# A change to a kernel

A Trainium2 kernel in Tile for eight cores. Each change is traced through the code before it is run; then its result is given, and at the end why.

## The inputs

From the reference program:

~~~python
kernel_name = 'mk_adaln_ffn_d1_seqx_r4_7fd389'
~~~

The reference program's inputs, by name, type and shape, before any split over the cores:

~~~text
x: bfloat16 [16, 256, 512]
cond_2048: bfloat16 [16, 512]
L0_cond_Wq: bfloat16 [256, 256]
L0_cond_Wk: bfloat16 [256, 256]
L0_cond_Wv: bfloat16 [256, 256]
L0_cond_b: bfloat16 [1]
L0_ffn_w_gate_up: bfloat16 [4096, 512]
L0_ffn_w_proj: bfloat16 [512, 2048]
~~~

## The kernel

This version passes the check below.

~~~python
import concourse.tile as tile
import concourse.bass as bass
from concourse import mybir
from concourse.masks import make_identity
BF = mybir.dt.bfloat16
F32 = mybir.dt.float32
I32 = mybir.dt.int32
U16 = mybir.dt.uint16
AF = mybir.ActivationFunctionType
ALU = mybir.AluOpType
AX = mybir.AxisListType
GROUP = [list(range(8))]
EPS = 1.1920928955078125e-07
SAFE = 64.0
def input_shard_spec():
    c = ("core_a", "core_b", "hbm")
    return {
        "x": (c, None, None),
        "cond_2048": (c, None),
        "L0_ffn_w_gate_up": (c, None),
        "L0_ffn_w_proj": (None, c),
    }
def kernel(tc, ins, outs):
    nc = tc.nc
    out = outs[0]
    x, cond = ins["x"], ins["cond_2048"]
    with tc.sbuf_pool(name="cs", bufs=1) as cs, \
         tc.sbuf_pool(name="wk", bufs=2) as wk, \
         tc.psum_pool(name="ps3", bufs=1) as ps3, \
         tc.psum_pool(name="ps1", bufs=2) as ps1, \
         tc.psum_pool(name="psV", bufs=1) as psV, \
         tc.psum_pool(name="psG", bufs=2) as psG, \
         tc.manual_schedule():
        wqkv = cs.tile([128, 3, 2, 256], BF, name="wqkv")
        xt = cs.tile([128, 4, 512], BF, name="xt")
        wg = cs.tile([128, 3072], BF, name="wg")
        mrow = cs.tile([8, 128], BF, name="mrow")
        xr = x[:, :, :].rearrange("b (k p) t -> p b k t", p=128)
        def load_w(i, n):
            nc.sync.dma_start(out=wqkv[:, i], in_=ins[n][:, :].rearrange("(a p) c -> p a c", p=128))
        wsrc = ins["L0_ffn_w_gate_up"][:, :].rearrange("(a p) d -> p a d", p=128)
        wdst = wg[:, 0:2048].rearrange("p (a d) -> p a d", a=4)
        load_w(0, "L0_cond_Wq")
        load_w(1, "L0_cond_Wk")
        nc.sync.dma_start(out=xt[:, 0:2], in_=xr[:, 0])
        nc.sync.dma_start(out=wdst, in_=wsrc)
        load_w(2, "L0_cond_Wv")
        nc.sync.dma_start(out=mrow[:], in_=cond[:, :].rearrange("b (k p) -> (b k) p", p=128))
        nc.sync.dma_start(out=xt[:, 2:4], in_=xr[:, 1])
        nc.sync.dma_start(out=wg[:, 2048:3072].rearrange("p (a d) -> p a d", a=4),
                          in_=ins["L0_ffn_w_proj"][:, :].rearrange("(a p) d -> p a d", p=128))
        warm = cs.tile([128, 512], BF, name="warm")
        nc.vector.memset(warm[:], 0.0)
        one = cs.tile([128, 1], F32, name="one")
        nc.vector.memset(one[:], 1.0)
        ones_bf = cs.tile([128, 1], BF, name="ones_bf")
        nc.vector.memset(ones_bf[:], 1.0)
        mhalf = cs.tile([128, 1], F32, name="mhalf")
        nc.vector.memset(mhalf[:], -0.5)
        tdum = cs.tile([128, 1], F32, name="tdum")
        nc.scalar.activation(tdum[:], one[:], AF.Exp)
        ident = cs.tile([128, 128], BF, name="ident")
        make_identity(nc, ident[:])
        pidx = cs.tile([128, 1], I32, name="pidx")
        nc.gpsimd.iota(pidx[:], pattern=[[0, 1]], base=0, channel_multiplier=1)
        jidx = cs.tile([128, 128], I32, name="jidx")
        nc.gpsimd.iota(jidx[:], pattern=[[1, 128]], base=0, channel_multiplier=0)
        ph = cs.tile([128, 1], I32, name="ph")
        nc.vector.tensor_scalar(ph[:], pidx[:], 4, None, op0=ALU.arith_shift_right)
        par = cs.tile([128, 1], I32, name="par")
        nc.vector.tensor_scalar(par[:], ph[:], 1, None, op0=ALU.bitwise_and)
        jh = cs.tile([128, 128], I32, name="jh")
        nc.vector.tensor_scalar(jh[:], jidx[:], 4, None, op0=ALU.arith_shift_right)
        phf = cs.tile([128, 1], F32, name="phf")
        nc.vector.tensor_copy(phf[:], ph[:])
        eo = cs.tile([128, 2], F32, name="eo")
        nc.vector.tensor_scalar(eo[:, 0:1], par[:], 0, None, op0=ALU.is_equal)
        nc.vector.tensor_scalar(eo[:, 1:2], par[:], 1, None, op0=ALU.is_equal)
        bdiag = cs.tile([128, 128], F32, name="bdiag")
        nc.vector.tensor_scalar(bdiag[:], jh[:], phf[:, 0:1], None, op0=ALU.is_equal)
        wps = ps3.tile([128, 3, 512], F32, name="wps", tag="t3")
        for _ in range(7):
            nc.tensor.matmul(wps[:, 0], warm[:, 0:128], warm[:], start=True, stop=True)
        wT = cs.tile([128, 3, 2, 256], BF, name="wT")
        def wtrans(i):
            tp = psG.tile([128, 2, 256], BF, name="tp", tag="g")
            for cb in range(2):
                for ob in range(2):
                    nc.tensor.transpose(tp[:, cb, ob * 128:(ob + 1) * 128],
                                        wqkv[:, i, ob, cb * 128:(cb + 1) * 128], ident[:])
            if i == 0:
                nc.scalar.mul(wT[:, 0], tp[:], 0.25)
            else:
                nc.vector.tensor_copy(wT[:, i], tp[:])
        mcol = cs.tile([128, 8], F32, name="mcol")
        def mask_cols():
            mps = psV.tile([128, 8], BF, name="mps", tag="v")
            nc.tensor.transpose(mps[:], mrow[:], ident[0:8, 0:8])
            nc.vector.tensor_copy(mcol[:], mps[:])
        qs, ks, vs, yT = {}, {}, {}, {}
        def qkv(c, first=False):
            b, ob = divmod(c, 2)
            osl = slice(ob * 128, ob * 128 + 128)
            qp = psG.tile([128, 512], F32, name="qp", tag="g")
            for cb in range(2):
                nc.tensor.matmul(qp[:], wT[:, 0, cb, osl], xt[:, 2 * b + cb], start=cb == 0, stop=cb == 1)
            kp = psG.tile([128, 512], F32, name="kp", tag="g")
            for cb in range(2):
                nc.tensor.matmul(kp[:], wT[:, 1, cb, osl], xt[:, 2 * b + cb], start=cb == 0, stop=cb == 1)
            kt = cs.tile([128, 512], BF, name=f"kt{c}")
            qe = cs.tile([128, 2, 512], BF, name=f"qe{c}")
            qm = wk.tile([128, 1], F32, name="qm")
            km = wk.tile([128, 1], F32, name="km")
            qk = wk.tile([128, 1], F32, name="qk")
            g = wk.tile([128, 2], F32, name="g")
            nc.vector.tensor_reduce(out=qm[:], in_=qp[:], op=ALU.max, axis=AX.X, apply_absolute_value=True)
            nc.vector.tensor_reduce(out=km[:], in_=kp[:], op=ALU.max, axis=AX.X, apply_absolute_value=True)
            if first:
                nc.scalar.copy(kt[:], kp[:])
            else:
                nc.vector.tensor_copy(kt[:], kp[:])
            nc.vector.tensor_mul(qk[:], qm[:], km[:])
            bp = psV.tile([128, 1], F32, name="bp", tag="v")
            nc.tensor.matmul(bp[:], bdiag[:], qk[:], start=True, stop=True)
            nc.vector.scalar_tensor_tensor(g[:], bp[:].broadcast_to([128, 2]), SAFE, eo[:],
                                           op0=ALU.is_le, op1=ALU.mult)
            nc.vector.tensor_scalar(qe[:, 0], qp[:], g[:, 0:1], None, op0=ALU.mult)
            if first:
                nc.scalar.mul(qe[:, 1], qp[:], g[:, 1:2])
            else:
                nc.vector.tensor_scalar(qe[:, 1], qp[:], g[:, 1:2], None, op0=ALU.mult)
            qs[c], ks[c] = qe, kt
        def vproj(b, h):
            if h == 0:
                va = cs.tile([128, 4, 16, 17], BF, name=f"va{b}")
                vs[b] = va
                nc.gpsimd.tensor_copy(va[:, :, :, 16],
                                      mcol[:, 4 * b:4 * b + 4].unsqueeze(2).broadcast_to([128, 4, 16]))
            va = vs[b]
            vp = psG.tile([128, 2, 16, 16], F32, name="vp", tag="g")
            for j in range(2):
                tb = 2 * h + j
                for cb in range(2):
                    nc.tensor.matmul(vp[:, j].rearrange("p a d -> p (a d)"),
                                     xt[:, 2 * b + cb, tb * 128:(tb + 1) * 128], wT[:, 2, cb],
                                     start=cb == 0, stop=cb == 1)
            for j in range(2):
                tb = 2 * h + j
                nc.vector.tensor_scalar(va[:, tb, :, 0:16], vp[:, j], mcol[:, 4 * b + tb:4 * b + tb + 1], None,
                                        op0=ALU.mult)
        sc, pt = {}, {}
        def scores(k):
            c, pr, kb = k // 8, (k % 8) // 4, k % 4
            t3 = ps3.tile([128, 3, 512], F32, name="t3")
            t1 = ps1.tile([128, 512], F32, name="t1")
            for i in range(4):
                r = 32 * i
                nc.tensor.matmul(t3[:, i] if i < 3 else t1[:], ks[c][r:r + 32, kb * 128:(kb + 1) * 128],
                                 qs[c][r:r + 32, pr], start=True, stop=True)
            sc[k] = (t3, t1)
        def exp_a(k):
            p = wk.tile([128, 4, 512], BF, name="p", bufs=9)
            nc.scalar.activation(p[:, 0:3], sc[k][0][:], AF.Exp)
            pt[k] = p
        def exp_b(k):
            nc.scalar.activation(pt[k][:, 3], sc[k][1][:], AF.Exp)
        pvt = {}
        def pv_head(c, pr, i):
            b, ob = divmod(c, 2)
            if i == 0:
                pvt[c, pr] = psV.tile([128, 4, 4, 17], F32, name="pv", tag="v")
            pv = pvt[c, pr]
            k0 = 8 * c + 4 * pr
            for qb in range(4):
                for kb in range(4):
                    nc.tensor.matmul(pv[:, qb, i], pt[k0 + kb][:, i, qb * 128:(qb + 1) * 128],
                                     vs[b][:, kb, 8 * ob + 2 * i + pr], start=kb == 0, stop=kb == 3)
            if i == 3:
                if pr == 0:
                    yT[c] = cs.tile([128, 4, 128], BF, name=f"y{c}")
                y = yT[c]
                rc = wk.tile([128, 4, 4], F32, name="rc")
                nc.vector.reciprocal(rc[:], pv[:, :, :, 16])
                nc.vector.tensor_tensor(y[:].rearrange("p q (h e d) -> p q h e d", e=2, d=16)[:, :, :, pr],
                                        pv[:, :, :, 0:16], rc[:].unsqueeze(3).broadcast_to([128, 4, 4, 16]),
                                        op=ALU.mult)
        WG = cs.tile([128, 8, 4, 512], BF, name="WG")
        WP = cs.tile([128, 8, 2, 512], BF, name="WP")
        def ternary(lo, hi, tag):
            n = (hi - lo) // 64
            w3 = wg[:, lo:hi].rearrange("p (g e) -> p g e", e=64)
            wa = wk.tile([128, hi - lo], BF, name=f"wa{tag}", bufs=1)
            am = wk.tile([128, n], F32, name=f"am{tag}", bufs=1)
            sq = wk.tile([128, n], BF, name=f"sc{tag}", bufs=1)
            th = wk.tile([128, n], F32, name=f"th{tag}", bufs=1)
            big = wk.tile([128, hi - lo], BF, name=f"big{tag}", bufs=1)
            sg = wk.tile([128, hi - lo], BF, name=f"sg{tag}", bufs=1)
            nc.vector.tensor_scalar(wa[:].bitcast(U16), wg[:, lo:hi].bitcast(U16), 0x7FFF, None, op0=ALU.bitwise_and)
            yield
            nc.vector.tensor_reduce(out=am[:], in_=w3, op=ALU.add, axis=AX.X, apply_absolute_value=True)
            nc.vector.tensor_scalar(sq[:], am[:], 1.0 / 64.0, 1e-8, op0=ALU.mult, op1=ALU.max)
            nc.vector.tensor_scalar(th[:], sq[:], 0.501953125, None, op0=ALU.mult)
            yield
            nc.vector.tensor_tensor(big[:].rearrange("p (g e) -> p g e", e=64),
                                    wa[:].rearrange("p (g e) -> p g e", e=64),
                                    th[:].unsqueeze(2).broadcast_to([128, n, 64]), op=ALU.is_gt)
            yield
            nc.vector.scalar_tensor_tensor(sg[:].bitcast(U16).rearrange("p (g e) -> p g e", e=64),
                                           w3.bitcast(U16), 0x8000,
                                           sq[:].bitcast(U16).unsqueeze(2).broadcast_to([128, n, 64]),
                                           op0=ALU.bitwise_and, op1=ALU.bitwise_or)
            yield
            nc.vector.tensor_tensor(sg[:], sg[:], big[:], op=ALU.mult)
            yield sg
        def run(gen):
            r = None
            for r in gen:
                pass
            return r
        def send_gu(q):
            mine = cs.tile([128, 4, 512], BF, name="mine_gu")
            for kb2 in range(2):
                tp = psG.tile([128, 2, 512], BF, name="tpw", tag="g")
                for j in range(2):
                    kb = 2 * kb2 + j
                    for rb in range(4):
                        nc.tensor.transpose(tp[:, j, rb * 128:(rb + 1) * 128],
                                            q[:, rb * 512 + kb * 128:rb * 512 + kb * 128 + 128], ident[:])
                nc.vector.tensor_copy(mine[:, 2 * kb2:2 * kb2 + 2], tp[:])
            with tc.collective(replica_groups=GROUP, shared_outs=[WG[:]], sems=1) as cc:
                inc = cc.remote_dma_broadcast_einops(WG[:].rearrange("p r a f -> p r (a f)"),
                                                     mine[:].rearrange("p a f -> p (a f)"),
                                                     remote_sem=cc.sems[0], repeat="R p f -> S p R f")
                cc.wait_inc(cc.sems[0], inc, acquire=[WG[:]])
        def send_p(q):
            mine = cs.tile([128, 2, 512], BF, name="mine_p")
            tp = psG.tile([128, 2, 512], BF, name="tpw", tag="g")
            for hb in range(2):
                for db in range(4):
                    nc.tensor.transpose(tp[:, hb, db * 128:(db + 1) * 128],
                                        q[:, db * 256 + hb * 128:db * 256 + hb * 128 + 128], ident[:])
            nc.vector.tensor_copy(mine[:], tp[:])
            with tc.collective(replica_groups=GROUP, shared_outs=[WP[:]], sems=1) as cc:
                inc = cc.remote_dma_broadcast_einops(WP[:].rearrange("p r a f -> p r (a f)"),
                                                     mine[:].rearrange("p a f -> p (a f)"),
                                                     remote_sem=cc.sems[0], repeat="R p f -> S p R f")
                cc.wait_inc(cc.sems[0], inc, acquire=[WP[:]])
        hT, h2T, gut = {}, {}, {}
        def gu_mm(c, u, tail=False):
            if u == 0:
                hT[c] = wk.tile([128, 16, 128], BF, name="h")
                h2T[c] = wk.tile([128, 16, 128], BF, name="h2")
            if tail and u % 2:
                gt = ps1.tile([128, 512], F32, name="gu1", tag="t1")
            else:
                gt = psG.tile([128, 512], F32, name="gu", tag="g")
            gu = gt[:].rearrange("p (a f) -> p a f", a=4)
            for i in range(4):
                hb = 2 * u + (i % 2)
                r = hb // 4 + (4 if i >= 2 else 0)
                for kb in range(4):
                    nc.tensor.matmul(gu[:, i], WG[:, r, kb, (hb % 4) * 128:(hb % 4) * 128 + 128], yT[c][:, kb],
                                     start=kb == 0, stop=kb == 3)
            gut[c, u] = gu
        def gu_act(c, u):
            gu = gut[c, u]
            h, h2 = hT[c], h2T[c]
            th = wk.tile([128, 2, 128], BF, name="tanh", bufs=3)
            nc.scalar.activation(th[:], gu[:, 0:2], AF.Tanh, scale=0.5)
            sl = wk.tile([128, 2, 128], BF, name="sl", bufs=3)
            nc.vector.scalar_tensor_tensor(sl[:], th[:], 1.0, gu[:, 0:2], op0=ALU.add, op1=ALU.mult)
            nc.vector.tensor_tensor(h[:, 2 * u:2 * u + 2], sl[:], gu[:, 2:4], op=ALU.mult)
            nc.gpsimd.tensor_tensor(h2[:, 2 * u:2 * u + 2], h[:, 2 * u:2 * u + 2],
                                    h[:, 2 * u:2 * u + 2], op=ALU.mult)
        ppt, invt = {}, {}
        def sumsq(c, tail=False):
            ss = (psG if tail else psV).tile([128, 1], F32, name="ss", tag="g" if tail else "v")
            for hb in range(16):
                nc.tensor.matmul(ss[:], h2T[c][:, hb], ones_bf[:], start=hb == 0, stop=hb == 15)
            v = wk.tile([128, 1], F32, name="v")
            nc.vector.tensor_scalar(v[:], ss[:], 1.0 / 2048.0, 4.0 * EPS, op0=ALU.mult, op1=ALU.add)
            inv = wk.tile([128, 1], F32, name="inv")
            nc.gpsimd.tensor_tensor(inv[:], v[:], mhalf[:], op=ALU.pow)
            invt[c] = inv
        def proj(c, part):
            if part == 0:
                ppt[c] = psV.tile([128, 512], F32, name="pp", tag="v")
            for hb in range(4 * part, 4 * part + 4):
                nc.tensor.matmul(ppt[c][:], hT[c][:, hb], WP[:, hb // 2, hb % 2], start=hb == 0, stop=hb == 15)
        def finish(c):
            b, ob = divmod(c, 2)
            o = cs.tile([128, 512], BF, name=f"o{c}")
            nc.vector.scalar_tensor_tensor(o[:], ppt[c][:], invt[c][:, 0:1], xt[:, c], op0=ALU.mult, op1=ALU.add)
            every = cs.tile([128, 8, 512], BF, name=f"every{c}")
            with tc.collective(replica_groups=GROUP, shared_outs=[every[:]], sems=1) as cc:
                inc = cc.remote_dma_broadcast_einops(every[:], o[:], remote_sem=cc.sems[0],
                                                     repeat="R p f -> S p R f")
                cc.wait_inc(cc.sems[0], inc, acquire=[every[:]])
            dst = out[:, ob * 128:(ob + 1) * 128, :].rearrange("(r b) p t -> b p r t", b=2)
            nc.sync.dma_start(out=dst[b], in_=every[:])
        wtrans(0)
        wtrans(1)
        qkv(0, first=True)
        scores(0)
        wtrans(2)
        mask_cols()
        qgu = run(ternary(0, 2048, "gu"))
        fill = {k: [] for k in range(40)}
        def at(k, cost, fn, *a, **kw):
            fill[k].append((fn, a, kw))
        at(0, 0, vproj, 0, 0)
        at(0, 0, vproj, 0, 1)
        at(1, 0, qkv, 1)
        at(3, 0, send_gu, qgu)
        at(4, 0, lambda: send_p(run(ternary(2048, 3072, "p"))))
        at(5, 0, qkv, 2)
        at(6, 0, vproj, 1, 0)
        at(6, 0, vproj, 1, 1)
        at(7, 0, qkv, 3)
        for c in range(4):
            for pr in range(2):
                for i in range(4):
                    at(8 * c + 4 * pr + 4, 0, pv_head, c, pr, i)
        pend = {k: [] for k in range(48)}
        def gu_at(k, c, u):
            fill[k].append((gu_mm, (c, u), {}))
            pend[k + 1].append((c, u))
        tail = []
        gk = 10
        for c in range(3):
            gk = max(gk, 8 * (c + 1) + 1)
            for u in range(8):
                if gk < 32:
                    gu_at(gk, c, u)
                    gk += 1
                else:
                    tail.append((c, u))
            pk = gk + 1
            if pk + 3 < 32:
                base = pk if pk % 4 == 1 else pk + (1 - pk) % 4
                at(base, 0, sumsq, c)
                at(base, 0, proj, c, 0)
                at(base, 0, proj, c, 1)
                at(base + 1, 0, proj, c, 2)
                at(base + 1, 0, proj, c, 3)
                at(base + 1, 0, finish, c)
                last_done = c
        for k in range(32):
            exp_a(k)
            for cu in pend[k]:
                gu_act(*cu)
            exp_b(k)
            for fn, a, kw in fill[k]:
                fn(*a, **kw)
            if k < 31:
                scores(k + 1)
        for cu in pend[32]:
            gu_act(*cu)
        for fn, a, kw in fill[32]:
            fn(*a, **kw)
        for c, u in tail:
            gu_mm(c, u, tail=True)
            gu_act(c, u)
        for c in range(last_done + 1, 3):
            for p in range(4):
                proj(c, p)
            sumsq(c, tail=True)
            finish(c)
        for u in range(8):
            gu_mm(3, u, tail=True)
            gu_act(3, u)
        for p in range(4):
            proj(3, p)
        sumsq(3, tail=True)
        finish(3)
~~~

## The check

Each version is built for the chip and then run in the instruction-level simulator with its race detector on. The run must end, and the outputs must be finite and agree with the reference within bounds. A version can fail by a data race, a semaphore race, a deadlock, NaN or inf, wrong values, a read of memory that it has not written, or a refusal by the build. The simulator fills memory that was never written with NaN and refuses most reads of bytes that still belong to an earlier tile. Tile gives a tile its slot at its first write; tiles of one tag take their slots in the order in which the code first writes them, while other ready work may be reordered; a deadlock over slots is found when the kernel is built.

## Change 1, to the kernel above

~~~diff
--- before.py
+++ after.py
@@ -43,9 +43,10 @@
         load_w(0, "L0_cond_Wq")
         load_w(1, "L0_cond_Wk")
         nc.sync.dma_start(out=xt[:, 0:2], in_=xr[:, 0])
-        nc.sync.dma_start(out=wdst, in_=wsrc)
+        nc.sync.dma_start(out=wdst[:, 0:2], in_=wsrc[:, 0:2])
+        nc.sync.dma_start(out=mrow[:], in_=cond[:, :].rearrange("b (k p) -> (b k) p", p=128))
         load_w(2, "L0_cond_Wv")
-        nc.sync.dma_start(out=mrow[:], in_=cond[:, :].rearrange("b (k p) -> (b k) p", p=128))
+        nc.sync.dma_start(out=wdst[:, 2:4], in_=wsrc[:, 2:4])
         nc.sync.dma_start(out=xt[:, 2:4], in_=xr[:, 1])
         nc.sync.dma_start(out=wg[:, 2048:3072].rearrange("p (a d) -> p a d", a=4),
                           in_=ins["L0_ffn_w_proj"][:, :].rearrange("(a p) d -> p a d", p=128))
@@ -78,6 +79,10 @@
         nc.vector.tensor_scalar(eo[:, 1:2], par[:], 1, None, op0=ALU.is_equal)
         bdiag = cs.tile([128, 128], F32, name="bdiag")
         nc.vector.tensor_scalar(bdiag[:], jh[:], phf[:, 0:1], None, op0=ALU.is_equal)
+        b64 = cs.tile([128, 128], BF, name="b64")
+        nc.vector.memset(b64[:], 0.0)
+        nc.vector.memset(b64[0:64, 0:64], 1.0)
+        nc.vector.memset(b64[64:128, 64:128], 1.0)
         wps = ps3.tile([128, 3, 512], F32, name="wps", tag="t3")
         for _ in range(7):
             nc.tensor.matmul(wps[:, 0], warm[:, 0:128], warm[:], start=True, stop=True)
@@ -177,116 +182,101 @@
                                      vs[b][:, kb, 8 * ob + 2 * i + pr], start=kb == 0, stop=kb == 3)
             if i == 3:
                 if pr == 0:
-                    yT[c] = cs.tile([128, 4, 128], BF, name=f"y{c}")
+                    yT[c] = cs.tile([128, 4, 2, 64], BF, name=f"y{c}")
                 y = yT[c]
                 rc = wk.tile([128, 4, 4], F32, name="rc")
                 nc.vector.reciprocal(rc[:], pv[:, :, :, 16])
-                nc.vector.tensor_tensor(y[:].rearrange("p q (h e d) -> p q h e d", e=2, d=16)[:, :, :, pr],
+                nc.vector.tensor_tensor(y[:, :, pr].rearrange("p q (h d) -> p q h d", d=16),
                                         pv[:, :, :, 0:16], rc[:].unsqueeze(3).broadcast_to([128, 4, 4, 16]),
                                         op=ALU.mult)
-        WG = cs.tile([128, 8, 4, 512], BF, name="WG")
-        WP = cs.tile([128, 8, 2, 512], BF, name="WP")
-        def ternary(lo, hi, tag):
-            n = (hi - lo) // 64
-            w3 = wg[:, lo:hi].rearrange("p (g e) -> p g e", e=64)
-            wa = wk.tile([128, hi - lo], BF, name=f"wa{tag}", bufs=1)
-            am = wk.tile([128, n], F32, name=f"am{tag}", bufs=1)
-            sq = wk.tile([128, n], BF, name=f"sc{tag}", bufs=1)
-            th = wk.tile([128, n], F32, name=f"th{tag}", bufs=1)
-            big = wk.tile([128, hi - lo], BF, name=f"big{tag}", bufs=1)
-            sg = wk.tile([128, hi - lo], BF, name=f"sg{tag}", bufs=1)
-            nc.vector.tensor_scalar(wa[:].bitcast(U16), wg[:, lo:hi].bitcast(U16), 0x7FFF, None, op0=ALU.bitwise_and)
-            yield
-            nc.vector.tensor_reduce(out=am[:], in_=w3, op=ALU.add, axis=AX.X, apply_absolute_value=True)
-            nc.vector.tensor_scalar(sq[:], am[:], 1.0 / 64.0, 1e-8, op0=ALU.mult, op1=ALU.max)
-            nc.vector.tensor_scalar(th[:], sq[:], 0.501953125, None, op0=ALU.mult)
-            yield
-            nc.vector.tensor_tensor(big[:].rearrange("p (g e) -> p g e", e=64),
-                                    wa[:].rearrange("p (g e) -> p g e", e=64),
-                                    th[:].unsqueeze(2).broadcast_to([128, n, 64]), op=ALU.is_gt)
-            yield
-            nc.vector.scalar_tensor_tensor(sg[:].bitcast(U16).rearrange("p (g e) -> p g e", e=64),
-                                           w3.bitcast(U16), 0x8000,
-                                           sq[:].bitcast(U16).unsqueeze(2).broadcast_to([128, n, 64]),
-                                           op0=ALU.bitwise_and, op1=ALU.bitwise_or)
-            yield
-            nc.vector.tensor_tensor(sg[:], sg[:], big[:], op=ALU.mult)
-            yield sg
-        def run(gen):
-            r = None
-            for r in gen:
-                pass
-            return r
-        def send_gu(q):
-            mine = cs.tile([128, 4, 512], BF, name="mine_gu")
-            for kb2 in range(2):
-                tp = psG.tile([128, 2, 512], BF, name="tpw", tag="g")
-                for j in range(2):
-                    kb = 2 * kb2 + j
-                    for rb in range(4):
-                        nc.tensor.transpose(tp[:, j, rb * 128:(rb + 1) * 128],
-                                            q[:, rb * 512 + kb * 128:rb * 512 + kb * 128 + 128], ident[:])
-                nc.vector.tensor_copy(mine[:, 2 * kb2:2 * kb2 + 2], tp[:])
-            with tc.collective(replica_groups=GROUP, shared_outs=[WG[:]], sems=1) as cc:
-                inc = cc.remote_dma_broadcast_einops(WG[:].rearrange("p r a f -> p r (a f)"),
-                                                     mine[:].rearrange("p a f -> p (a f)"),
-                                                     remote_sem=cc.sems[0], repeat="R p f -> S p R f")
-                cc.wait_inc(cc.sems[0], inc, acquire=[WG[:]])
-        def send_p(q):
-            mine = cs.tile([128, 2, 512], BF, name="mine_p")
-            tp = psG.tile([128, 2, 512], BF, name="tpw", tag="g")
-            for hb in range(2):
-                for db in range(4):
-                    nc.tensor.transpose(tp[:, hb, db * 128:(db + 1) * 128],
-                                        q[:, db * 256 + hb * 128:db * 256 + hb * 128 + 128], ident[:])
-            nc.vector.tensor_copy(mine[:], tp[:])
-            with tc.collective(replica_groups=GROUP, shared_outs=[WP[:]], sems=1) as cc:
-                inc = cc.remote_dma_broadcast_einops(WP[:].rearrange("p r a f -> p r (a f)"),
-                                                     mine[:].rearrange("p a f -> p (a f)"),
-                                                     remote_sem=cc.sems[0], repeat="R p f -> S p R f")
-                cc.wait_inc(cc.sems[0], inc, acquire=[WP[:]])
+        WA = [cs.tile([128, 8, 1024], BF, name=f"WA{i}") for i in range(3)]
+        wst = {}
+        def w_load(i, evac):
+            tp = psG.tile([128, 1024], BF, name="tpw", tag="g")
+            for j in range(8):
+                if i < 2:
+                    src = wg[:, (2 * i + j % 2) * 512 + (j // 2) * 128:][:, 0:128]
+                else:
+                    src = wg[:, 2048 + (j % 4) * 256 + (j // 4) * 128:][:, 0:128]
+                nc.tensor.transpose(tp[:, j * 128:(j + 1) * 128], src, ident[:])
+            raw = wk.tile([128, 1024], BF, name="wraw")
+            if evac == "act":
+                nc.scalar.copy(raw[:], tp[:])
+            else:
+                nc.vector.tensor_copy(raw[:], tp[:])
+            ab = wk.tile([128, 1024], BF, name="wabs")
+            nc.vector.tensor_scalar(ab[:].bitcast(U16), raw[:].bitcast(U16), 0x7FFF, None, op0=ALU.bitwise_and)
+            wst[i] = (raw, ab)
+        def w_scale(i):
+            raw, ab = wst[i]
+            half = wk.tile([128, 1024], BF, name="whalf")
+            for j in range(2):
+                sp = psG.tile([128, 512], F32, name="sp", tag="g")
+                nc.tensor.matmul(sp[:], b64[:], ab[:, j * 512:(j + 1) * 512], start=True, stop=True)
+                nc.vector.tensor_scalar(half[:, j * 512:(j + 1) * 512], sp[:], 1.0 / 128.0, 0.5e-8,
+                                        op0=ALU.mult, op1=ALU.max)
+            wst[i] = (raw, ab, half)
+        def w_send(i):
+            raw, ab, half = wst[i]
+            nc.vector.tensor_tensor(ab[:], ab[:], half[:], op=ALU.is_gt)
+            nc.vector.tensor_scalar(raw[:].bitcast(U16), raw[:].bitcast(U16), 0x8000, None, op0=ALU.bitwise_and)
+            nc.vector.tensor_tensor(raw[:].bitcast(U16), raw[:].bitcast(U16), half[:].bitcast(U16),
+                                    op=ALU.bitwise_or)
+            mine = cs.tile([128, 1024], BF, name=f"mine{i}")
+            nc.vector.tensor_tensor(mine[:], raw[:], ab[:], op=ALU.mult)
+            with tc.collective(replica_groups=GROUP, shared_outs=[WA[i][:]], sems=1) as cc:
+                inc = cc.remote_dma_broadcast_einops(WA[i][:], mine[:], remote_sem=cc.sems[0],
+                                                     repeat="R p f -> S p R f")
+                cc.wait_inc(cc.sems[0], inc, acquire=[WA[i][:]])
         hT, h2T, gut = {}, {}, {}
-        def gu_mm(c, u, tail=False):
-            if u == 0:
+        HBS = ((0, 1, 4, 5), (8, 9, 12, 13), (2, 3, 6, 7), (10, 11, 14, 15))
+        def gu_mm(hc, u, tail=False):
+            c, pr = divmod(hc, 2)
+            if pr == 0 and u == 0:
                 hT[c] = wk.tile([128, 16, 128], BF, name="h")
                 h2T[c] = wk.tile([128, 16, 128], BF, name="h2")
             if tail and u % 2:
                 gt = ps1.tile([128, 512], F32, name="gu1", tag="t1")
             else:
                 gt = psG.tile([128, 512], F32, name="gu", tag="g")
-            gu = gt[:].rearrange("p (a f) -> p a f", a=4)
-            for i in range(4):
-                hb = 2 * u + (i % 2)
-                r = hb // 4 + (4 if i >= 2 else 0)
+            gu = gt[:].rearrange("p (a f) -> p a f", a=8)
+            ysl = yT[c][:, :, pr]
+            for i in range(8):
+                hb = HBS[u][i % 4]
+                r = hb // 4 + (4 if i >= 4 else 0)
+                wv = WA[(hb % 4) // 2][:, r].rearrange("p (k f) -> p k f", k=4)
                 for kb in range(4):
-                    nc.tensor.matmul(gu[:, i], WG[:, r, kb, (hb % 4) * 128:(hb % 4) * 128 + 128], yT[c][:, kb],
+                    nc.tensor.matmul(gu[:, i], wv[:, kb, (hb % 2) * 128:(hb % 2) * 128 + 128], ysl[:, kb],
                                      start=kb == 0, stop=kb == 3)
-            gut[c, u] = gu
-        def gu_act(c, u):
-            gu = gut[c, u]
-            h, h2 = hT[c], h2T[c]
-            th = wk.tile([128, 2, 128], BF, name="tanh", bufs=3)
-            nc.scalar.activation(th[:], gu[:, 0:2], AF.Tanh, scale=0.5)
-            sl = wk.tile([128, 2, 128], BF, name="sl", bufs=3)
-            nc.vector.scalar_tensor_tensor(sl[:], th[:], 1.0, gu[:, 0:2], op0=ALU.add, op1=ALU.mult)
-            nc.vector.tensor_tensor(h[:, 2 * u:2 * u + 2], sl[:], gu[:, 2:4], op=ALU.mult)
-            nc.gpsimd.tensor_tensor(h2[:, 2 * u:2 * u + 2], h[:, 2 * u:2 * u + 2],
-                                    h[:, 2 * u:2 * u + 2], op=ALU.mult)
+            gut[hc, u] = gu
+        def gu_act(hc, u):
+            c, pr = divmod(hc, 2)
+            gu = gut[hc, u]
+            th = wk.tile([128, 4, 64], BF, name="tanh", bufs=3)
+            nc.scalar.activation(th[:], gu[:, 0:4], AF.Tanh)
+            sl = wk.tile([128, 4, 64], BF, name="sl", bufs=3)
+            nc.vector.scalar_tensor_tensor(sl[:], th[:], 1.0, gu[:, 0:4], op0=ALU.add, op1=ALU.mult)
+            hd = hT[c][:, 4 * u:4 * u + 4].rearrange("p j (i e d) -> p j i e d", e=2, d=16)[:, :, :, pr]
+            h2d = h2T[c][:, 4 * u:4 * u + 4].rearrange("p j (i e d) -> p j i e d", e=2, d=16)[:, :, :, pr]
+            nc.vector.tensor_tensor(hd, sl[:].rearrange("p j (i d) -> p j i d", d=16),
+                                    gu[:, 4:8].rearrange("p j (i d) -> p j i d", d=16), op=ALU.mult)
+            nc.gpsimd.tensor_tensor(h2d, hd, hd, op=ALU.mult)
         ppt, invt = {}, {}
         def sumsq(c, tail=False):
             ss = (psG if tail else psV).tile([128, 1], F32, name="ss", tag="g" if tail else "v")
             for hb in range(16):
                 nc.tensor.matmul(ss[:], h2T[c][:, hb], ones_bf[:], start=hb == 0, stop=hb == 15)
             v = wk.tile([128, 1], F32, name="v")
-            nc.vector.tensor_scalar(v[:], ss[:], 1.0 / 2048.0, 4.0 * EPS, op0=ALU.mult, op1=ALU.add)
+            nc.vector.tensor_scalar(v[:], ss[:], 0.25 / 2048.0, EPS / 16.0, op0=ALU.mult, op1=ALU.add)
             inv = wk.tile([128, 1], F32, name="inv")
             nc.gpsimd.tensor_tensor(inv[:], v[:], mhalf[:], op=ALU.pow)
             invt[c] = inv
-        def proj(c, part):
-            if part == 0:
-                ppt[c] = psV.tile([128, 512], F32, name="pp", tag="v")
-            for hb in range(4 * part, 4 * part + 4):
-                nc.tensor.matmul(ppt[c][:], hT[c][:, hb], WP[:, hb // 2, hb % 2], start=hb == 0, stop=hb == 15)
+        def proj(c, lo, hi, tail=False):
+            if lo == 0:
+                ppt[c] = (psG if tail else psV).tile([128, 512], F32, name="pp", tag="g" if tail else "v")
+            for j in range(lo, hi):
+                hb = HBS[j // 4][j % 4]
+                nc.tensor.matmul(ppt[c][:], hT[c][:, j], WA[2][:, hb // 2, (hb % 2) * 512:(hb % 2) * 512 + 512], start=j == 0, stop=j == 15)
         def finish(c):
             b, ob = divmod(c, 2)
             o = cs.tile([128, 512], BF, name=f"o{c}")
@@ -302,74 +292,93 @@
         wtrans(1)
         qkv(0, first=True)
         scores(0)
-        wtrans(2)
-        mask_cols()
-        qgu = run(ternary(0, 2048, "gu"))
-        fill = {k: [] for k in range(40)}
-        def at(k, cost, fn, *a, **kw):
+        w_load(0, "act")
+        w_scale(0)
+        fill = {k: [] for k in range(64)}
+        post = {k: [] for k in range(64)}
+        def at(k, fn, *a, **kw):
             fill[k].append((fn, a, kw))
-        at(0, 0, vproj, 0, 0)
-        at(0, 0, vproj, 0, 1)
-        at(1, 0, qkv, 1)
-        at(3, 0, send_gu, qgu)
-        at(4, 0, lambda: send_p(run(ternary(2048, 3072, "p"))))
-        at(5, 0, qkv, 2)
-        at(6, 0, vproj, 1, 0)
-        at(6, 0, vproj, 1, 1)
-        at(7, 0, qkv, 3)
+        at(0, mask_cols)
+        at(0, w_send, 0)
+        at(1, wtrans, 2)
+        at(1, vproj, 0, 0)
+        at(1, vproj, 0, 1)
+        at(2, w_load, 1, "dve")
+        at(2, w_scale, 1)
+        at(3, w_send, 1)
+        at(4, qkv, 1)
+        at(6, w_load, 2, "dve")
+        at(6, w_scale, 2)
+        at(7, w_send, 2)
+        at(9, vproj, 1, 0)
+        at(10, vproj, 1, 1)
+        at(11, qkv, 2)
+        at(19, qkv, 3)
+        START = 7
+        pending = []
+        gq = [(hc, u) for hc in range(8) for u in range(4)]
+        pj = []
+        for hc in range(8):
+            base = 4 * hc + 4
+            c, pr = divmod(hc, 2)
+            spread = (0, 0, 1, 1) if pr == 0 else (0, 0, 1, 1)
+            for i in range(4):
+                at(base + spread[i], pv_head, c, pr, i)
+        done_at = {}
+        k = START
+        late = []
+        for hc, u in gq:
+            k = max(k, 4 * hc + 4 + 2)
+            if k < 32:
+                at(k, gu_mm, hc, u)
+                post[k + 1].append((hc, u))
+                done_at[hc] = k + 1
+                k += 1
+            else:
+                late.append((hc, u))
+        proj_done = -1
         for c in range(4):
-            for pr in range(2):
-                for i in range(4):
-                    at(8 * c + 4 * pr + 4, 0, pv_head, c, pr, i)
-        pend = {k: [] for k in range(48)}
-        def gu_at(k, c, u):
-            fill[k].append((gu_mm, (c, u), {}))
-            pend[k + 1].append((c, u))
-        tail = []
-        gk = 10
-        for c in range(3):
-            gk = max(gk, 8 * (c + 1) + 1)
-            for u in range(8):
-                if gk < 32:
-                    gu_at(gk, c, u)
-                    gk += 1
-                else:
-                    tail.append((c, u))
-            pk = gk + 1
-            if pk + 3 < 32:
-                base = pk if pk % 4 == 1 else pk + (1 - pk) % 4
-                at(base, 0, sumsq, c)
-                at(base, 0, proj, c, 0)
-                at(base, 0, proj, c, 1)
-                at(base + 1, 0, proj, c, 2)
-                at(base + 1, 0, proj, c, 3)
-                at(base + 1, 0, finish, c)
-                last_done = c
+            if 2 * c + 1 in done_at and (2 * c + 1, 0) not in late and not any(x[0] == 2 * c + 1 for x in late):
+                b = done_at[2 * c + 1] + 1
+                while b % 4 != 2:
+                    b += 1
+                if b + 1 < 32:
+                    at(b, sumsq, c)
+                    at(b, proj, c, 0, 8)
+                    at(b + 1, proj, c, 8, 16)
+                    at(b + 1, finish, c)
+                    proj_done = c
         for k in range(32):
             exp_a(k)
-            for cu in pend[k]:
+            for cu in post[k]:
                 gu_act(*cu)
             exp_b(k)
             for fn, a, kw in fill[k]:
                 fn(*a, **kw)
             if k < 31:
                 scores(k + 1)
-        for cu in pend[32]:
+        for cu in post[32]:
             gu_act(*cu)
-        for fn, a, kw in fill[32]:
-            fn(*a, **kw)
-        for c, u in tail:
-            gu_mm(c, u, tail=True)
-            gu_act(c, u)
-        for c in range(last_done + 1, 3):
-            for p in range(4):
-                proj(c, p)
+        for kk in (32, 33):
+            for fn, a, kw in fill[kk]:
+                fn(*a, **kw)
+        todo = [c for c in range(proj_done + 1, 4)]
+        prev = None
+        for j, (hc, u) in enumerate(late):
+            if todo and todo[0] < hc // 2 and todo[0] < 3:
+                c = todo.pop(0)
+                if prev:
+                    gu_act(*prev)
+                    prev = None
+                sumsq(c)
+                proj(c, 0, 16)
+                finish(c)
+            gu_mm(hc, u, tail=True)
+            if prev:
+                gu_act(*prev)
+            prev = (hc, u)
+        gu_act(*prev)
+        for c in todo:
+            proj(c, 0, 16, tail=True)
             sumsq(c, tail=True)
             finish(c)
-        for u in range(8):
-            gu_mm(3, u, tail=True)
-            gu_act(3, u)
-        for p in range(4):
-            proj(3, p)
-        sumsq(3, tail=True)
-        finish(3)
~~~

### Trace

1. Hunks in order.
 - DMA hunk: the `wg` gate/up load is split into `wdst[:, 0:2]` and `wdst[:, 2:4]`, and the `mrow` load moves between them.
 - `b64` hunk: a new bf16 [128,128] tile holds two 64x64 blocks of ones.
 - `yT` becomes [128,4,2,64], with `pr` outermost in the channels.
 - `ternary`, `send_gu`, `send_p`, `WG` and `WP` give way to `w_load`, `w_scale`, `w_send` and `WA[0..2]`. These use psG tag "g", wk tiles `wraw`, `wabs` and `whalf`, and three collectives.
 - `gu_mm` and `gu_act` work on half chunks `hc` (0..7) with order `HBS`. `sumsq` gets new constants. `proj` takes `lo, hi`.
 - The schedule is rebuilt: `fill`, `post`, pv heads spread over two trips, and psV tag "v" users placed at new trips.

2. Loads. `wdst[:, 0:2]` and `wdst[:, 2:4]` together cover columns 0..2047 of `wg`. `w_load(0)` reads row blocks 0 and 1 (`(2 * i + j % 2) * 512`), and `w_load(1)` reads blocks 2 and 3. `w_load(2)` reads from 2048 up, filled by the unchanged last load. Every byte has a writer.

3. Is the new quantisation layout consistent? For i<2, slot j holds `kb = j // 2` and `rb = j % 2`, that is column kb*256 + rb*128. `gu_mm` views `WA` as `k=4`, f=256 and takes `(hb % 2) * 128`, which matches. `(hb % 4) // 2` is 0 for hb 0,1,4,5,8,9,12,13 (u=0,1) and 1 for the rest (u=2,3). For i=2, slot j holds db=j%4, hb=j//4, and `proj` reads `(hb % 2) * 512` at rank `hb // 2`. The transpose puts the groups of 64 on partitions, and `b64` sums each half.

4. Do the values survive the factor of one half? `half` is scale/2, so gate, up and projection weights are all halved. `AF.Tanh` without `scale=0.5` then gives tanh(g/2), and `(th + 1) * gu` gives silu(g). Multiplied by up/2, h is half of its true value. `0.25 / 2048.0` times a quarter of the true sum, plus `EPS / 16.0`, is (mean square + EPS)/16, so `inv` is four times the true one. The product with pp carries 1/2 from h and 1/2 from the weight: 4 x 1/4 = 1. The threshold compares bf16 `ab > half`: the next bf16 above half gives a quotient of 0.5 + 2^-8/m with m<2, above 0.501953125, so it agrees with the old comparison.

5. Operand rules. Transposes write bf16 `tp` from bf16 `wg`; `tpw` at 1024 bf16 is 2 KiB, one bank. `sp` is 512 fp32, one bank. GpSimd touches only `h` and `h2`, in SBUF. `hd` has three free dimensions. `WA` totals 3 x 16 KiB, the old 32 + 16 KiB.

6. `p` has `bufs=9`. hc's four `p` tiles are born at trips 4hc..4hc+3 and last read in fill[4hc+5], so no more than nine need be live. `h` has two buffers: `hT[2]` is first written after chunk 0's proj, planned for trip 19. psG: a `gu` tile of fill[k] is read in `post[k + 1]`, before fill[k+1] asks for two more slots. These orders hold as planned.

7. psV has `bufs=1`; its tag "v" serves `mps`, `bp`, `pv`, `ss` and `pp`. Can a second of these be first written while an earlier one still needs work that the code places later? pv occupies trips 4hc+4 and 4hc+5: 4-5, 8-9, 12-13, 16-17, 20-21 and so on. `at(4, qkv, 1)` is registered before the pv heads, so its `bp` is finished with before pv at trip 4. qkv(2) at 11 falls between 9 and 12. qkv(3) at 19 falls between 17 and 20. So pv against `bp` is closed.

8. Where do `pp` tiles land? gu trips: hc 0 starts at max(7, 6) = 7 and uses 7,8,9,10. hc 1 starts at max(11, 10) = 11 and uses 11..14, so `done_at[1]` = 15. For c=0, b = 16, and `while b % 4 != 2` moves it to 18. `b + 1 < 32` holds. So fill[18] gets `sumsq(0)` and `proj(0, 0, 8)`, and fill[19] gets `proj(0, 8, 16)` and `finish(0)`. For c=1, hc 3 uses 19..22, `done_at[3]` = 23, and b becomes 26: trips 26 and 27, with no qkv there.

9. Order inside fill[19]. `at(19, qkv, 3)` is registered first, then `gu_mm(3, 0)`, and last `proj(0, 8, 16)` and `finish(0)`. At trip 18 `pp` takes the only "v" slot with `lo == 0`. At trip 19 `qkv(3)` runs `bp = psV.tile(..., tag="v")` and `nc.tensor.matmul(bp[:], bdiag[:], qk[:] ...)`. That first write needs the slot of `pp`. `pp` is last read by the `scalar_tensor_tensor` in `finish(0)`, which needs matmuls j = 8..15, and these stand after the `bp` matmul on TensorE.

10. Could another order release it? The j = 8..15 matmuls need no new slot and do not depend on qkv(3), so moving them ahead would break the cycle. The pools sit under `tc.manual_schedule()`, which by its name keeps the written order; its body is not printed. The Trainium skill's tensor engine page says only LDWEIGHTS is pulled ahead and matmuls stay in program order, so the engine will not lift proj past `bp`. VectorE meets the same order: the `g` instruction that reads `bp` precedes the read of `pp` in `finish`. In written order the loop is bp -> release of pp -> finish(0) -> proj(0, 8, 16) -> behind bp.

11. Remaining places. c=2 has `done_at[5]` = 31, b = 34, so it goes to the tail, where `sumsq(2)`, `proj(2, 0, 16)` and `finish(2)` run together after pv of trips 32 and 33. c=3 uses tag "g" in the tail after the last `gu_act`, with `ss` and `pp` in its two slots. Neither crosses another tile.

12. Weighing. Arithmetic, layouts and loads hold up. The one fault is at trip 19: `bp` of `qkv(3)` asks for the single psV slot while half-accumulated `pp` of chunk 0 holds it, with the rest of its accumulation placed later. The forecast is a slot deadlock, found at the build. The doubt left is whether the schedule may lift the later proj matmuls.

Verdict before the run: it deadlocks (chance of passing: 14 in 100).

### Result

The version deadlocked.

~~~text
concourse.bass_interp.DeadlockException: Deadlock detected!
Tile bp_1352 (needed by I-1353, InstMatmult from kernel.py::129) is waiting for a slot of tag 'v' of pool 'psV' (bufs=1); all of that tag's slots are held by pp_1312.
If the tiles on a line above must be live at the same time, raise bufs= for their tag or give some of them another tag.
Core 0, ins I-1354, InstTensorScalarPtr from kernel.py::130 deadlocked waiting for instruction I-1353, InstMatmult from kernel.py::129 to complete in instruction I-1354
Core 0, ins I-1355, InstTensorScalarPtr from kernel.py::132 deadlocked waiting for instruction I-1354, InstTensorScalarPtr from kernel.py::130 to complete in instruction I-1355
Core 0, ins I-1356, InstTensorScalarPtr from kernel.py::136 deadlocked waiting for instruction I-1354, InstTensorScalarPtr from kernel.py::130 to complete in instruction I-1356
Core 0, ins I-1356, InstTensorScalarPtr from kernel.py::136 deadlocked waiting for instruction I-1355, InstTensorScalarPtr from kernel.py::132 to start in instruction I-1356
Core 0, ins I-1358, InstMatmult from kernel.py::249 deadlocked waiting for instruction I-1353, InstMatmult from kernel.py::129 to start in instruction I-1358
Core 0, ins I-1359, InstMatmult from kernel.py::249 deadlocked waiting for instruction I-1358, InstMatmult from kernel.py::249 to start in instruction I-1359
Core 0, ins I-1360, InstMatmult from kernel.py::249 deadlocked waiting for instruction I-1359, InstMatmult from kernel.py::249 to start in instruction I-1360
Core 0, ins I-1363, InstMatmult from kernel.py::249 deadlocked 
~~~

## Trying a fix

Step 9 found this fault: `bp_1352`, needed by matmul I-1353, waits for the one psV slot of tag "v", held by `pp_1312` of chunk 0. Change 1's line `at(19, qkv, 3)` set it off. The repair places `qkv(3)` where no "v" tile is half used.

~~~diff
--- before.py
+++ after.py
@@ -314,5 +314,5 @@
         at(10, vproj, 1, 1)
         at(11, qkv, 2)
-        at(19, qkv, 3)
+        at(15, qkv, 3)
         START = 7
         pending = []
~~~

At trip 15 the "v" slot is free: `pv` uses trips 12, 13 and 16, 17, and chunk 0's `pp` starts at 18. The tile `gu` of trip 14 is read in `post[15]`, so `qp` and `kp` find psG slots, as at trip 11. Chunk 3's first scores come at the end of trip 23. `pp` at 26, 27 and the tail meet no `bp`. The risk left is a hidden fault in values or in the collectives. Chance of passing: 88 in 100.

The patched version passed the check.

The pass confirms that moving `qkv(3)` to trip 15 removes the slot cycle and that no second fault which the check can find stood behind it; the patched version was not run on a chip. The patch cures the fault for the check. It gives up only the late place of `qkv(3)`, four trips nearer its first use. Trip 18 is another place by the code, since `qkv(3)` is registered ahead of `sumsq(0)`; no run tested it.

## Why change 1 failed

A tag with `bufs=1` holds one live tile: the next first write waits for the last use of the one before. That rule comes from the message and the pool's line; the written order comes from the fill lists. The kernel before the change placed its last `qkv` at trip 7 and its first `pp` at trip 21, so no `bp` fell inside a `pp`.

On a chip. The build stops while the instructions are being ordered, so no program exists and nothing reaches a chip.

The trace in hindsight. The forecast was right, and by the right cause. Step 9 decided it, and step 8 supplied the trips, which recount correctly. Two sentences do not hold, and neither changes the verdict. Step 5 says that GpSimd touches only `h` and `h2`; it also computes `inv` from `v` and `mhalf` and copies `mcol` into `va`, all of it in SBUF. Step 10 says that moving matmuls j = 8..15 ahead would break the cycle; by its own remark on VectorE, the read of `pp` in `finish(0)` would still stand behind the `g` instruction that needs `bp`, so `finish(0)` would have to move as well.

Step 10 rested on the name of `tc.manual_schedule()`, whose body is not printed. The result agrees with the written order: I-1358, from line 249, which is the matmul of `gu_mm`, waits for I-1353 "to start", so it was not lifted past it. The pass of the patched version supports the simulated values behind steps 3 and 4, since the patch leaves that arithmetic alone.

To carry over. When work is moved between trips of a hand-ordered schedule, list for each tag, in PSUM or SBUF, the span of each tile from first write to last use, and check that at no point are more tiles open than the tag has slots. With one slot, no other user of the tag, including a small temporary inside a helper, may be first written inside another's span if work which that other tile still needs stands behind this write, or behind what waits for it, in an engine's order, same-trip registration order included.
